# A change to a kernel

A Trainium2 kernel in raw Bass. Each change is traced through the code before it is run; then its result is given, and at the end why.

## The inputs

From the reference program:

~~~python
kernel_name = 'mk_flamingo_gated_d2_seqx_r4_1937d4'
~~~

The reference program's inputs, by name, type and shape:

~~~text
x: float32 [16, 256, 256]
ctx_1024: float32 [16, 77, 256]
mask_1x1xSxS2_fk0: float32 [1, 1, 256, 77]
mask_BxS2_bf0: bool [16, 77]
g_xattn: float32 [2]
g_ffn: float32 [2]
L0_xattn_Wq: float32 [256, 256]
L0_xattn_bq: float32 [256]
L0_xattn_Wk: float32 [256, 256]
L0_xattn_bk: float32 [256]
L0_xattn_Wv: float32 [256, 256]
L0_xattn_bv: float32 [256]
L0_xattn_Wp: float32 [256, 256]
L0_xattn_bp: float32 [256]
L0_ffn_gate_w: float32 [8, 256]
L0_ffn_w1: float32 [8, 256, 256]
L0_ffn_b1: float32 [8, 256]
L0_ffn_w2: float32 [8, 256, 256]
L0_ffn_b2: float32 [8, 256]
L0_ffn_w3: float32 [8, 256, 256]
L0_ffn_b3: float32 [8, 256]
L0_ffn_sw1: float32 [256, 256]
L0_ffn_sb1: float32 [256]
L0_ffn_sw2: float32 [256, 256]
L0_ffn_sb2: float32 [256]
L0_ffn_sw3: float32 [256, 256]
L0_ffn_sb3: float32 [256]
L1_xattn_Wq: float32 [256, 256]
L1_xattn_bq: float32 [256]
L1_xattn_Wk: float32 [256, 256]
L1_xattn_bk: float32 [256]
L1_xattn_Wv: float32 [256, 256]
L1_xattn_bv: float32 [256]
L1_xattn_Wo: float32 [256, 256]
L1_xattn_bo: float32 [256]
L1_xattn_ln1_g: float32 [256]
L1_xattn_ln1_b: float32 [256]
L1_xattn_W1: float32 [256, 1024]
L1_xattn_b1: float32 [1024]
L1_xattn_W2: float32 [1024, 256]
L1_xattn_b2: float32 [256]
L1_xattn_ln2_g: float32 [256]
L1_xattn_ln2_b: float32 [256]
L1_ffn_ln1_g: float32 [256]
L1_ffn_ln1_b: float32 [256]
L1_ffn_w1: float32 [1024, 256]
L1_ffn_b1: float32 [1024]
L1_ffn_ln2_g: float32 [1024]
L1_ffn_ln2_b: float32 [1024]
L1_ffn_w2: float32 [256, 1024]
L1_ffn_b2: float32 [256]
~~~

## The kernel

This version passes the check below. Parts that the changes do not touch are left out, as marked.

~~~python
import numpy as np
from contextlib import ExitStack
import concourse.bass as bass
from concourse import mybir
from concourse.alu_op_type import AluOpType as ALU
F32 = mybir.dt.float32
F32R = mybir.dt.float32r
U8 = mybir.dt.uint8
U32 = mybir.dt.uint32
I32 = mybir.dt.int32
ACT = mybir.ActivationFunctionType
AX = mybir.AxisListType
P = 128
BATCH, SEQ, DIM = 16, 256, 256
CTX = 77
CTXP = CTX + 1
HEADS, HD = 16, 16
EXPERTS = 8
KC = DIM // P
TILES = BATCH * SEQ // P
BT = SEQ // P
# ... lines 22 to 26 left out
MT = 4
MB = TILES // MT
MN = MT * P
HID = 1024
HC = HID // P
EPS = 1e-5
MASKED = -1e30
MATRIX = KC * DIM
# ... lines 35 to 58 left out
    first = chunk * P // CTXP
# ... lines 60 to 70 left out
def after(engine, semaphore, value):
    if not (isinstance(value, int) and value <= 0):
        engine.wait_ge(semaphore, value)
class Block:
    def __init__(self, n, parity, half, base=0):
        self.n, self.z, self.half, self.base = n, parity, half, base
        self.count = n + base
    def next(self):
        return Block(self.n + 1, 1 - self.z, self.half + self.z, self.base)
    def last(self):
        return Block(self.n - 1, 1 - self.z, self.half - (1 - self.z), self.base)
def paired_blocks(engine, count, body, base=0, reach=1):
# ... lines 83 to 129 left out
def flamingo_kernel(nc, d, out, stages=4):
# ... lines 131 to 135 left out
    with root:
        def sb(scope, name, shape, dt=F32):
            return scope.enter_context(nc.sbuf_tensor("s_" + name, shape, dt))
        def sem(name):
            return root.enter_context(nc.semaphore(name))
# ... lines 141 to 149 left out
        gates = sb(root, "gates", [P, 4])
# ... lines 151 to 162 left out
        class AttentionSignals:
# ... lines 164 to 167 left out
            small_in = sem("a_small_in")
            bias_round = sem("a_bias_round")
            bias_split = sem("a_bias_split")
# ... lines 171 to 178 left out
            bn_done = sem("a_bn_done")
            ln_stats = sem("a_ln_stats")
            ln_eps = sem("a_ln_eps")
            ln_rstd = sem("a_ln_rstd")
            ln_done = sem("a_ln_done")
# ... lines 184 to 206 left out
            o_split = sem("a_o_split")
            y_ps = sem("a_y_ps")
            y_done = sem("a_y_done")
            mixed = sem("a_mixed")
# ... lines 211 to 222 stand in the diff
                self.bias_raw = sb(scope, n + "bias_raw", [1, DIM])
                self.bias_hi = sb(scope, n + "bias_hi", [1, DIM], F32R)
                self.bias_lo = sb(scope, n + "bias_lo", [1, DIM], F32R)
                self.bq, self.bk = COL_BQ[stage], COL_BK[stage]
# ... lines 227 to 231 left out
                self.x_hi = sb(scope, n + "x_hi", [P, KC, SEQ], F32R)
                self.x_lo = sb(scope, n + "x_lo", [P, KC, SEQ], F32R)
# ... lines 234 to 253 left out
                if stage == 0:
                    self.mask_raw = sb(scope, n + "mask_raw", [P, BT, CTXP])
                    self.mask = sb(scope, n + "mask", [P, BT, CTXP], F32R)
# ... lines 257 to 263 stand in the diff
                    self.mask = sb(scope, n + "mask", [1, BATCH, CTXP], F32R)
                self.scores = PSUM[:, 0:4, :].rearrange("p (b c) n -> p b c n", b=2)
                self.prob_t_ps = PSUM[:, 4:6, :].rearrange("p c (h n) -> p (c h) n", n=P)[:, 0:PC]
                self.o_ps = PSUM[:, 6, 0:HPC * VW].rearrange("p (h n) -> p h n", n=VW)
                self.o_t_bank = PSUM[:, 6, :]
# ... lines 269 to 275 stand in the diff
                    if s == 1:
# ... lines 277 to 283 stand in the diff
                dve.wait_ge(a.mixed, 2 * b.n + 2)
            def ln_stats(b):
                if a.stage == 0:
                    dve.wait_ge(a.x_in[b.z], 16 * (b.half + 1))
                for t in range(BT):
                    last = dve.bn_stats(a.stats[:, t, :], x[:, bass.ds(BT * b.n + t, 1), :])
                last.then_inc(a.bn_done, 1)
            def ln_aggregate(b):
                if isinstance(b.n, int):
                    dve.wait_ge(a.bn_done, b.count + 1)
                for t in range(BT):
                    last = dve.bn_aggr(a.mv[:, t, :], a.stats[:, t, :])
                last.then_inc(a.ln_stats, 1)
            def ln_apply(b):
                dve.wait_ge(a.ln_rstd, b.count + 1)
# ... lines 299 to 304 left out
                last.then_inc(a.ln_done, 1)
            def x_residue(b):
                dve.wait_ge(a.x_round, b.count + 1)
                dve.tensor_tensor(a.x_lo[:].rearrange("p k n -> p (k n)"), a.misc,
                                  a.x_hi[:].bitcast(F32).rearrange("p k n -> p (k n)"),
                                  ALU.subtract).then_inc(a.x_split, 1)
# ... lines 311 to 317 left out
            def keys_values(b):
# ... lines 319 to 323 left out
                dve.tensor_tensor(a.v[b.z][:, :, 0:HD],
                                  a.misc[0:CTXP, DIM:2 * DIM].rearrange("p (h n) -> p h n", n=HD),
                                  a.bv[:].rearrange("p (h n) -> p h n", n=HD),
                                  ALU.add).then_inc(a.kv_done, 1)
# ... lines 328 to 352 left out
            def residual(b):
# ... lines 354 to 358 left out
                else:
                    kept = z_kept[:, bass.ds(BT * b.n, BT), :]
                    dve.wait_ge(a.ln_kept, b.n + 1)
                    dve.tensor_tensor(kept, y, kept, ALU.add).then_inc(a.y_done, 1)
            dve.wait_ge(consts_done, 1)
            dve.wait_ge(gates_done, 1)
            dve.wait_ge(a.small_in, 32 * (a.stage + 1))
# ... lines 366 to 374 left out
            def body(b, behind, ahead):
# ... lines 376 to 390 left out
                if ahead:
                    x_residue(b.next())
# ... lines 393 to 398 left out
                score_max(b, 3)
                normalise(b, 1)
                if behind:
# ... lines 402 to 407 stand in the diff
            residual(final)
        def attention_on_scalar(act, a):
            def x_rounded(b):
                act.wait_ge(a.xt_ps, b.count + 1)
                after(act, a.q_ps, b.count)
                act.activation(a.x_hi[:].rearrange("p k n -> p (k n)"), a.misc, ACT.Copy).then_inc(a.x_round, 1)
            def q_rounded(b):
                act.wait_ge(a.q_ps, b.count + 1)
                for m in range(KC):
                    last = act.activation(a.q_hi[b.z][:, m, :], a.misc[:, m * SEQ:(m + 1) * SEQ], ACT.Identity,
                                          bias=cols[:, a.bq + m:a.bq + m + 1])
                last.then_inc(a.q_round, 1)
            def exponential(b, j):
                act.wait_ge(a.scores_read, UNITS * b.count + j + 1)
                act.activation(a.prob[j % 2], a.prob[j % 2], ACT.Exp,
                               scale=HD ** -0.5).then_inc(a.exp_done, 1)
            def transposed(b, j):
# ... lines 425 to 427 left out
                act.activation(a.prob_t[j % 2][:], a.prob_t_ps, ACT.Copy).then_inc(a.pt_done, 1)
            def o_rounded(b):
                act.wait_ge(a.ot_ps, b.count + 1)
                act.activation(a.o_hi[:].rearrange("p k n -> p (k n)"), a.o_t_bank, ACT.Copy).then_inc(a.o_round, 1)
# ... lines 432 to 591 left out
        def attention_on_gpsimd(pool, a, z_kept, side_job):
            def split_context(b):
# ... lines 594 to 597 left out
                pool.tensor_tensor(a.ctx_lo[b.z][:], a.ctx[b.z][:], a.ctx_hi[b.z][:].bitcast(F32),
                                   ALU.subtract).then_inc(a.ctx_split, 1)
            def inverse_std(b):
                pool.wait_ge(a.ln_stats, b.count + 1)
                after(pool, a.ln_done, b.count)
                pool.tensor_tensor(a.var_eps[:], a.mv[:, :, 1], eps_tile[:, 0:BT], ALU.add).then_inc(a.ln_eps, 1)
                pool.wait_ge(a.ln_eps, b.count + 1)
                pool.tensor_tensor(a.rstd[:], a.var_eps[:], neghalf[:, 0:BT], ALU.pow).then_inc(a.ln_rstd, 1)
            def keep_query(b):
                pool.wait_ge(a.ln_done, b.count + 1)
                pool.tensor_tensor(z_kept[:, bass.ds(BT * b.n, BT), :], a.xn[:], one([P, BT, DIM]),
                                   ALU.mult).then_inc(a.ln_kept, 1)
            def diagonal_keys(b):
# ... lines 611 to 613 left out
                pool.tensor_tensor(a.k_rest[:], a.k[:], a.k_round[:].bitcast(F32),
                                   ALU.subtract).then_inc(a.k_residue, 1)
                pool.wait_ge(a.k_residue, b.count + 1)
                hm = headmask[:].unsqueeze(2).broadcast_to([P, HPC, CTXP])
                for part, kd in ((a.k, a.kd_hi), (a.k_rest, a.kd_lo)):
                    for m in range(KC):
                        last = pool.tensor_tensor(kd[b.z][:, m], part[:, m, :].unsqueeze(1).broadcast_to([P, HPC, CTXP]),
# ... lines 621 to 646 stand in the diff
            def body(b, behind, ahead):
                if ahead > 1 and a.stage == 1:
                    slots_of(b.next().next())
                if ahead:
                    inverse_std(b.next())
                if ahead > 1 and a.stage == 1:
                    fetch(b.next().next())
                if ahead:
                    diagonal_keys(b.next())
                    if a.stage == 1:
# ... lines 657 to 661 left out
        class TokenSignals:
            bn_done = sem("t_bn_done")
            ln_stats = sem("t_ln_stats")
            ln_rstd = sem("t_ln_rstd")
            ln_done = sem("t_ln_done")
# ... lines 667 to 669 left out
        class Mixture(TokenSignals):
            def __init__(self, scope):
# ... lines 672 to 771 left out
        def mixture_on_sync(sp, m):
# ... lines 773 to 783 left out
            sorted_x, sorted_y = (d[n].rearrange("(t p) c -> p t c", p=P) for n in ("sorted_x", "sorted_y"))
# ... lines 785 to 903 left out
        def mixture_on_vector(dve, m):
            def ln_stats(b):
# ... lines 906 to 912 left out
            def ln_apply(b):
                dve.wait_ge(m.ln_rstd, 2 * (b.n + 1))
                for t in range(MT):
                    xt = x[:, bass.ds(MT * b.n + t, 1), :].rearrange("p o c -> p (o c)")
# ... lines 917 to 1008 left out
            rows = 2 * EXPERTS
# ... lines 1010 to 1024 left out
            def add(b):
# ... lines 1026 to 1043 left out
            def x_residue(g, j):
                dve.wait_ge(m.t_round, SHARED + GROUP * g.n + j + 1)
                dve.tensor_tensor(m.x_lo[j % 2][:, :, 0:P], m.xt_bank[:, :, 0:P], m.x_hi[j % 2][:, :, 0:P].bitcast(F32),
                                  ALU.subtract).then_inc(m.t_split, 1)
# ... lines 1048 to 1064 left out
        def mixture_on_tensor(pe, m):
# ... lines 1066 to 1160 left out
            def down(g, j, w):
# ... lines 1162 to 1164 left out
                pe.wait_ge(m.y_done, SHARED + n)
# ... lines 1166 to 1168 left out
            pe.wait_ge(m.bias_split, 1)
# ... lines 1170 to 1182 left out
            for j in (GROUP - 2, GROUP - 1):
                down(final_group, j, weights(final_group, j))
        class ParameterSignals(TokenSignals):
            small_in = sem("p_small_in")
# ... lines 1187 to 1215 stand in the diff
                self.base = BATCH
                self.const_done = sem("f_const_done")
                self.y_sum = sem("f_y_sum")
                self.bn2_done = sem("f_bn2_done")
                self.agg2_done = sem("f_agg2_done")
                self.ln2_stats = sem("f_ln2_stats")
                self.agg1_done = sem("f_agg1_done")
                self.ln2_rstd = sem("f_ln2_rstd")
                self.out_scaled = sem("f_out_scaled")
                self.out_ready = sem("f_out_ready")
                self.x_done = sem("f_x_done")
                self.x1_scaled = sem("f_x1_scaled")
                self.up_done = sem("f_up_done")
                self.gelu_done = sem("f_gelu_done")
# ... lines 1230 to 1249 stand in the diff
                    act.wait_ge(f.up_done, at + 1)
                    after(act, f.h_split, at - 3)
                    act.activation(f.h[m % 4][:], f.up_ps[:, m % 4], ACT.Gelu,
                                   bias=cols[:, COL_FB1 + m:COL_FB1 + m + 1]).then_inc(f.gelu_done, 1)
                    act.wait_ge(f.gelu_done, at + 1)
                    act.activation(f.h_hi[m % 4][:], f.h[m % 4][:], ACT.Copy).then_inc(f.h_round, 1)
                    if m == HC - 1 and ahead:
                        x_rounded(b.next())
                if not ahead:
# ... lines 1259 to 1265 stand in the diff
            def norm_2(b):
                pool.wait_ge(f.ln2_stats, b.n + 1)
                pool.tensor_tensor(f.rstd2[:], f.var2[:], neghalf[:, 0:MT], ALU.pow).then_inc(f.ln2_rstd, 1)
            norm_1(Block(0, 0, 0, f.base))
            def body(b, behind, ahead):
                for m in range(HC):
                    at = HC * b.n + m
# ... lines 1273 to 1275 left out
                        norm_1(b.next())
                    pool.wait_ge(f.h_round, at + 1)
                    pool.tensor_tensor(f.h_lo[m % 4][:], f.h[m % 4][:], f.h_hi[m % 4][:].bitcast(F32),
                                       ALU.subtract).then_inc(f.h_split, 1)
# ... lines 1280 to 1310 stand in the diff
                                  ALU.subtract).then_inc(f.x_split, 1)
            def sums(b):
                dve.wait_ge(f.y_ps, b.n + 1)
                if isinstance(b.n, int):
# ... lines 1315 to 1317 left out
                dve.tensor_tensor(f.y[:].rearrange("p t c -> p (t c)"), f.y_ps_bank.rearrange("p b n -> p (b n)"),
                                  f.x1[b.z][:].rearrange("p t c -> p (t c)"), ALU.add).then_inc(f.y_sum, 1)
                dve.wait_ge(f.y_sum, b.n + 1)
                for t in range(MT):
                    last = dve.bn_stats(f.stats2[:, t, :], f.y[:, t])
                last.then_inc(f.bn2_done, 1)
            def aggregate_2(b, covered):
                if not covered:
                    dve.wait_ge(f.bn2_done, b.n + 1)
                for t in range(MT):
                    last = dve.bn_aggr(f.mv2[:, t, :], f.stats2[:, t, :])
                last.then_inc(f.agg2_done, 1)
                dve.wait_ge(f.agg2_done, b.n + 1)
                dve.tensor_scalar(f.var2[:], f.mv2[:, :, 1], EPS, None, ALU.add).then_inc(f.ln2_stats, 1)
            def apply_2(b):
                for t in range(MT):
                    last = dve.scalar_tensor_tensor(f.y[:, t], f.y[:, t], f.mv2[:, t, 0:1], f.out_g[:], ALU.subtract, ALU.mult)
# ... lines 1335 to 1337 left out
                for t in range(MT):
                    last = dve.scalar_tensor_tensor(f.y[:, t], f.y[:, t], f.rstd2[:, t:t + 1], f.out_b[:], ALU.mult, ALU.add)
                last.then_inc(f.out_ready, 1)
            def residual(b):
# ... lines 1342 to 1368 stand in the diff
                if not behind:
                    ternary_weights_on_vector(dve, w)
                if ahead:
                    x_residue(b.next())
# ... lines 1373 to 1376 left out
            sums(final)
# ... lines 1378 to 1380 left out
        def ffn_on_tensor(pe, f):
            w1 = [both[:, 0:KC * HID].rearrange("p (k n) -> p k n", k=KC) for both in (ffn_hi, ffn_lo)]
            w2 = [both[:, KC * HID:].rearrange("p (k n) -> p k n", k=HC) for both in (ffn_hi, ffn_lo)]
            def transpose_x(b):
                pe.wait_ge(f.ln_done, b.count + 1)
# ... lines 1386 to 1390 left out
            def up(b, m):
# ... lines 1392 to 1394 left out
                product(pe, f.up_ps[:, m % 4], [(w1[0][:, k, part], w1[1][:, k, part], f.x_hi[b.z][:, k], f.x_lo[b.z][:, k])
                                                for k in range(KC)]).then_inc(f.up_done, 1)
            def down(b, m):
                if m == 0:
                    after(pe, f.y_sum, b.n)
                    for half in range(2):
                        for n, part in enumerate((f.bias_hi, f.bias_lo)):
# ... lines 1402 to 1404 left out
                pe.wait_ge(f.h_split, HC * b.n + m + 1)
                for t in range(MT):
                    part = slice(t * P, (t + 1) * P)
                    last = product(pe, f.y_ps_bank[:, t // 2, t % 2 * DIM:(t % 2 + 1) * DIM],
                                   [(f.h_hi[m % 4][:, part], f.h_lo[m % 4][:, part], w2[0][:, m], w2[1][:, m])],
                                   start=False, stop=m == HC - 1)
# ... lines 1411 to 1426 stand in the diff
                down(b, HC - 2)
                down(b, HC - 1)
            paired_blocks(pe, MB, body, f.base)
        class Ternary(ParameterSignals):
            def __init__(self, scope):
                self.raw = sb(scope, "t_raw", [P, 2, TER_COLS])
                self.code = sb(scope, "t_code", [P, 2, TER_COLS], F32R)
                self.rows_hi = sb(scope, "t_rows_hi", [P, 2, HC, P], F32R)
                self.rows_lo = sb(scope, "t_rows_lo", [P, 2, HC, P], F32R)
                self.sums = sb(scope, "t_sums", [P, 2])
                self.size = sb(scope, "t_size", [P, 2])
                self.scale = sb(scope, "t_scale", [P, 2])
                self.gate = sb(scope, "t_gate", [P, 1])
                self.neg_gate = sb(scope, "t_neg_gate", [P, 1])
                self.base = BATCH + MB
                self.raw_in = sem("r_raw_in")
                self.sums_done = sem("r_sums_done")
                self.total_ps = sem("r_total_ps")
                self.size_done = sem("r_size_done")
                self.code_done = sem("r_code_done")
                self.scale_done = sem("r_scale_done")
                self.bias_scaled = sem("r_bias_scaled")
                self.rows_round = sem("r_rows_round")
                self.rows_split = sem("r_rows_split")
                self.rows_ps = sem("r_rows_ps")
                self.rows_done = sem("r_rows_done")
                self.agg1_done = sem("r_agg1_done")
                self.xk_ps = sem("r_xk_ps")
                self.x_affine = sem("r_x_affine")
                self.up_done = sem("r_up_done")
                self.gelu_done = sem("r_gelu_done")
                self.gh_done = sem("r_gh_done")
                self.bn2_done = sem("r_bn2_done")
                self.agg2_done = sem("r_agg2_done")
                self.norm_step = sem("r_norm_step")
                self.rg_done = sem("r_rg_done")
                self.ht_ps = sem("r_ht_ps")
                self.h_round = sem("r_h_round")
                self.h_split = sem("r_h_split")
                self.y_ps = sem("r_y_ps")
                self.centred = sem("r_centred")
                self.x_shift = sem("r_x_shift")
                self.x_done = sem("r_x_done")
            def work_buffers(self, work):
                two, four = range(2), range(4)
# ... lines 1472 to 1502 left out
        def ternary_weights_on_tensor(pe, w):
            pe.wait_ge(w.sums_done, 1)
            pe.matmul(w.total, ones[:], w.sums[:], start=True, stop=True).then_inc(w.total_ps, 1)
# ... lines 1506 to 1536 left out
        def ternary_on_scalar(act, w):
# ... lines 1538 to 1543 left out
            def x_affine(b, k):
# ... lines 1545 to 1547 left out
                act.activation(w.xa[:, k], w.xt_bank, ACT.Identity, scale=cols[:, COL_G1 + k:COL_G1 + k + 1],
                               bias=cols[:, COL_T1 + k:COL_T1 + k + 1]).then_inc(w.x_affine, 1)
# ... lines 1550 to 1552 left out
            def gelu(b, t):
# ... lines 1554 to 1557 left out
                act.activation(w.h[t % 2][:], w.up_ps[:, t % 2].rearrange("p b n -> p (b n)"), ACT.Gelu,
                               scale=w.size[:, 0:1]).then_inc(w.gelu_done, 1)
            def rounded(b, t):
# ... lines 1561 to 1563 left out
                act.activation(w.h_hi[t % 2][:], w.ht_bank.rearrange("p b (k n) -> p (b k) n", n=P),
                               ACT.Copy).then_inc(w.h_round, 1)
# ... lines 1566 to 1583 left out
        def ternary_on_gpsimd(pool, w):
            pool.wait_ge(f.x_done, MB)
            def inverse_std(b):
                pool.wait_ge(w.ln_stats, b.count + 1)
                pool.tensor_tensor(w.rstd1[:], w.var1[:], neghalf[:, 0:MT], ALU.pow).then_inc(w.ln_rstd, 1)
# ... lines 1589 to 1593 left out
            def norm_2(b, t):
                at = MT * b.n + t
                pool.wait_ge(w.agg2_done, at + 1)
                pool.tensor_tensor(w.var2[t][:], w.mv2[t][:, 1:2], eps_tile[:, 0:1], ALU.add).then_inc(w.norm_step, 1)
                pool.wait_ge(w.norm_step, 2 * at + 1)
                pool.tensor_tensor(w.rstd2[t][:], w.var2[t][:], neghalf[:, 0:1], ALU.pow).then_inc(w.norm_step, 1)
                pool.wait_ge(w.norm_step, 2 * at + 2)
                pool.tensor_tensor(w.rg[t][:], w.rstd2[t][:], w.neg_gate[:], ALU.mult).then_inc(w.rg_done, 1)
            def shift(b):
                pool.wait_ge(w.ln_done, b.count + 1)
                xb = x[:, bass.ds(MT * b.n, MT), :]
                pool.tensor_tensor(xb, xb, w.shift_row[:].unsqueeze(1).broadcast_to([P, MT, DIM]),
                                   ALU.add).then_inc(w.x_shift, 1)
            inverse_std(Block(0, 0, 0, w.base))
            pool.wait_ge(w.small_in, 80)
            pool.wait_ge(w.rows_done, 2)
            def body(b, behind, ahead):
                for t in range(MT):
                    scale_h(b, t)
                    if t == 1 and ahead:
                        inverse_std(b.next())
                    norm_2(b, t)
# ... lines 1616 to 1618 left out
        def ternary_on_vector(dve, w):
            def stats_1(b):
                for t in range(MT):
                    last = dve.bn_stats(w.stats1[:, t, :], x[:, bass.ds(MT * b.n + t, 1), :])
                last.then_inc(w.bn_done, 1)
            def aggregate_1(b):
                if isinstance(b.n, int):
                    dve.wait_ge(w.bn_done, b.count + 1)
                for t in range(MT):
                    last = dve.bn_aggr(w.mv1[:, t, :], w.stats1[:, t, :])
                last.then_inc(w.agg1_done, 1)
                dve.wait_ge(w.agg1_done, b.n + 1)
                dve.tensor_scalar(w.var1[:], w.mv1[:, :, 1], 1.0 + EPS, EPS * EPS, ALU.mult, ALU.add).then_inc(w.ln_stats, 1)
            def apply_1(b):
                dve.wait_ge(w.ln_rstd, b.count + 1)
                after(dve, w.xk_ps, KC * b.n)
                for t in range(MT):
                    last = dve.tensor_scalar(w.xn[:, t, :], x[:, bass.ds(MT * b.n + t, 1), :].rearrange("p o c -> p (o c)"),
                                             w.mv1[:, t, 0:1], w.rstd1[:, t:t + 1], ALU.subtract, ALU.mult)
                last.then_inc(w.ln_done, 1)
            def x_residue(b):
                dve.wait_ge(w.x_round, b.count + 1)
                dve.tensor_tensor(w.x_lo[b.z][:], w.xa[:], w.x_hi[b.z][:].bitcast(F32), ALU.subtract).then_inc(w.x_split, 1)
# ... lines 1642 to 1647 left out
            def aggregate_2(b, t):
                if isinstance(b.n, int):
                    dve.wait_ge(w.bn2_done, MT * b.n + t + 1)
                dve.bn_aggr(w.mv2[t][:], w.stats2[t][:].rearrange("p c s -> p (c s)")).then_inc(w.agg2_done, 1)
            def residue(b, t):
                dve.wait_ge(w.h_round, MT * b.n + t + 1)
                dve.tensor_tensor(w.h_lo[t % 2][:], w.ht_bank.rearrange("p b (k n) -> p (b k) n", n=P),
                                  w.h_hi[t % 2][:].bitcast(F32), ALU.subtract).then_inc(w.h_split, 1)
            def residual(b, t):
# ... lines 1657 to 1660 left out
                dve.scalar_tensor_tensor(w.y[:], w.mean_row[:], w.mv2[t][:, 0:1], w.y_bank, ALU.mult,
                                         ALU.subtract).then_inc(w.centred, 1)
                dve.wait_ge(w.centred, at + 1)
                if t == 0:
                    dve.wait_ge(w.x_shift, b.n + 1)
                xt = x[:, bass.ds(at, 1), :].rearrange("p o c -> p (o c)")
                dve.scalar_tensor_tensor(xt, w.y[:], w.rg[t][:], xt, ALU.mult, ALU.add).then_inc(w.x_done, 1)
            dve.wait_ge(f.x_done, MB)
            first = Block(0, 0, 0, w.base)
            stats_1(first)
            aggregate_1(first)
            dve.wait_ge(w.small_in, 80)
            dve.wait_ge(w.scale_done, 1)
            dve.tensor_scalar(w.b1[:], w.b1[:], w.scale[0:1, 0:1], None, ALU.mult).then_inc(w.bias_scaled, 1)
            dve.wait_ge(w.rows_ps, 1)
            dve.tensor_copy(w.mean_row[:], w.rows_ps_bank[:, 0])
            dve.tensor_scalar(w.shift_row[:], w.b2[:], gates[:, 3:4], None, ALU.mult).then_inc(w.rows_done, 1)
            apply_1(first)
            dve.wait_ge(w.rows_done, 1)
            dve.scalar_tensor_tensor(w.shift_row[:], w.rows_ps_bank[:, 1], w.gate[:], w.shift_row[:], ALU.mult,
                                     ALU.add).then_inc(w.rows_done, 1)
            dve.wait_ge(w.bias_round, 2)
            dve.tensor_tensor(w.b1_lo[:], w.b1[:], w.b1_hi[:].bitcast(F32), ALU.subtract).then_inc(w.bias_split, 1)
            x_residue(first)
            def body(b, behind, ahead):
                for t in range(MT):
                    if t == 2 and ahead:
                        apply_1(b.next())
                    if t == 3 and ahead:
                        x_residue(b.next())
# ... lines 1691 to 1709 left out
        def ternary_on_tensor(pe, w):
            w1 = w.code[:, 0].rearrange("p (k n) -> p k n", k=KC)
            w2 = w.code[:, 1].rearrange("p (k n) -> p k n", k=HC)
            def transpose_x(b, k):
                if k == 0:
                    pe.wait_ge(w.ln_done, b.count + 1)
# ... lines 1716 to 1757 left out
            pe.wait_ge(w.bias_split, 2)
# ... lines 1759 to 1785 left out
        a0 = Attention(0, early_scope)
        early_scope.close()
        mix_scope = root.enter_context(ExitStack())
        mix = Mixture(mix_scope)
        mix_scope.close()
        layer1_scope = root.enter_context(ExitStack())
# ... lines 1792 to 1802 stand in the diff
        side_in = [sem(f"side_in{z}") for z in range(2)]
        side_round = sem("side_round")
        side_split = sem("side_split")
# ... lines 1806 to 1810 left out
        def _(sp):
            def load(a, b):
                if a.stage == 0:
                    after(sp, a.x_in[b.z], 16 * b.half)
                    sp.dma_start(tiles(b), x_dram[:, bass.ds(BT * b.n, BT), :]).then_inc(a.x_in[b.z], 16)
                after(sp, a.ctx_split, b.count - 1)
                sp.dma_start(a.ctx[b.z][:], ctx_dram[bass.ds(b.n, 1)].rearrange("o p k n -> p (o k) n")).then_inc(a.ctx_in[b.z], 16)
# ... lines 1818 to 1824 left out
            def load_moe(b):
                after(sp, side_split, b.count - 1)
                sp.dma_start(moe_raw[b.z][:], d["moe_w"][:, bass.ds(b.n * MOE_CHUNK, MOE_CHUNK)]).then_inc(side_in[b.z], 16)
# ... lines 1828 to 1885 left out
        def _(pool):
# ... lines 1887 to 1911 left out
            def split_ffn(b):
# ... lines 1913 to 1916 left out
                pool.tensor_tensor(ffn_lo[:, part], ffn_raw[b.z][:], ffn_hi[:, part].bitcast(F32),
                                   ALU.subtract).then_inc(side_split, 1)
            if stages > 2:
                pool.wait_ge(mix.y_done, SHARED + SORTED)
# ... lines 1921 to 1929 left out
        def _(act):
            act.dma_start(a0.w_raw[:, 1], d["wa0"][:, 1]).then_inc(a0.w_in[1], 16)
            act.dma_start(a0.w_raw[:, 2], d["wa0"][:, 2]).then_inc(a0.w_in[2], 16)
            act.dma_start(cols[:], d["cols"]).then_inc(consts_in, 16)
            act.dma_start(a0.bv[:], d["bv"][0].partition_broadcast(CTXP)).then_inc(a0.small_in, 16)
            act.dma_start(a0.w_raw[:, 0], d["wa0"][:, 0]).then_inc(a0.w_in[0], 16)
            act.dma_start(a0.bias_raw[:], d["bias"][0:1]).then_inc(a0.small_in, 16)
            act.dma_start(gates_raw[:], d["gates"].partition_broadcast(P)).then_inc(consts_in, 16)
            act.wait_ge(pool_const, 5)
            act.dma_start(a0.mask_raw[:, :, 0:CTX], d["mask_q"].rearrange("(t p) n -> p t n", p=P)).then_inc(a0.mask_in, 16)
            act.dma_start(a0.w_raw[:, 3], d["wa0"][:, 3]).then_inc(a0.w_in[3], 16)
            for n, i in enumerate(WA_ORDER):
                act.wait_ge(a0.w_in[i], 16)
                act.activation(a0.w_hi[:, i].rearrange("p k n -> p (k n)"), a0.w_raw[:, i], ACT.Copy).then_inc(a0.w_round, 1)
                if n == 0:
                    act.wait_ge(consts_in, 32)
                    act.wait_ge(a0.small_in, 32)
                    act.activation(a0.bias_hi[:], a0.bias_raw[:], ACT.Copy).then_inc(a0.bias_round, 1)
                    act.activation(gates[:], gates_raw[:], ACT.Tanh).then_inc(gates_done, 1)
# ... lines 1949 to 1951 left out
            if stages > 2:
                act.wait_ge(mix.y_done, SHARED + SORTED)
                for i in WA_ORDER:
                    act.dma_start(a1.w_raw[:, i], d["wa1"][:, i]).then_inc(a1.w_in[i], 16)
# ... lines 1956 to 1961 stand in the diff
                    if n == 0:
                        act.wait_ge(a1.small_in, 64)
                        act.activation(a1.bias_hi[:], a1.bias_raw[:], ACT.Copy).then_inc(a1.bias_round, 1)
                attention_on_scalar(act, a1)
# ... lines 1966 to 1970 left out
        def _(dve):
            dve.wait_ge(pool_const, 9)
            dve.tensor_copy(a0.ident[:], ident[:]).then_inc(a0.y_done, 1)
            dve.tensor_copy(ones_r[:], ones[:]).then_inc(consts_done, 1)
            dve.wait_ge(a0.bias_round, 1)
            dve.tensor_tensor(a0.bias_lo[:], a0.bias_raw[:], a0.bias_hi[:].bitcast(F32), ALU.subtract).then_inc(a0.bias_split, 1)
            for n, i in enumerate(WA_ORDER):
                dve.wait_ge(a0.w_round, n + 1)
                dve.tensor_tensor(a0.w_lo[:, i].rearrange("p k n -> p (k n)"), a0.w_raw[:, i],
                                  a0.w_hi[:, i].bitcast(F32).rearrange("p k n -> p (k n)"), ALU.subtract).then_inc(a0.w_split, 1)
            dve.wait_ge(a0.mask_in, 16)
            dve.tensor_scalar(a0.mask[:], a0.mask_raw[:], 0.0, MASKED, ALU.is_equal, ALU.mult).then_inc(a0.mask_done, 1)
            attention_on_vector(dve, a0, None)
            if stages > 1:
                mixture_on_vector(dve, mix)
            if stages > 2:
                dve.wait_ge(mix.y_done, SHARED + SORTED)
                dve.wait_ge(a1.bias_round, 2)
                dve.tensor_tensor(a1.bias_lo[:], a1.bias_raw[:], a1.bias_hi[:].bitcast(F32), ALU.subtract).then_inc(a1.bias_split, 1)
                for n, i in enumerate(WA_ORDER):
                    dve.wait_ge(a1.w_round, 4 + n + 1)
                    dve.tensor_tensor(a1.w_lo[:, i].rearrange("p k n -> p (k n)"), a1.w_raw[:, i],
                                      a1.w_hi[:, i].bitcast(F32).rearrange("p k n -> p (k n)"), ALU.subtract).then_inc(a1.w_split, 1)
                dve.wait_ge(a1.mask_in, 32)
                dve.wait_ge(a1.v_ones, 4)
# ... lines 1996 to 2002 stand in the diff
                ternary_on_vector(dve, w)
        @block.tensor
        def _(pe):
# ... lines 2006 to 2008 left out
            if stages > 2:
                attention_on_tensor(pe, a1)
# ... lines 2011 to 2025 left out
~~~

## The check

Each version is built for the chip and then run in the instruction-level simulator with its race detector on. The run must end, and the outputs must be finite and agree with the reference within bounds. A version can fail by a data race, a semaphore race, a deadlock, NaN or inf, wrong values, a read of memory that it has not written, or a refusal by the build. The simulator fills memory that was never written with NaN and refuses most reads of bytes that still belong to an earlier tile.

## Change 1, to the kernel above

~~~diff
--- before.py
+++ after.py
@@ -211,12 +211,12 @@
             slot_copied = sem("a_slot_copied")
             mask_cast = sem("a_mask_cast")
         class Attention(AttentionSignals):
-            def __init__(self, stage, scope, sums=None):
+            def __init__(self, stage, scope, sums=None, w_raw=None):
                 self.stage = stage
                 self.base = BATCH * stage
                 n = f"a{stage}_"
                 two = range(2)
-                self.w_raw = sb(scope, n + "w_raw", [P, 4, MATRIX])
+                self.w_raw = w_raw if stage else sb(scope, n + "w_raw", [P, 4, MATRIX])
                 self.w_hi = sb(scope, n + "w_hi", [P, 4, KC, DIM], F32R)
                 self.w_lo = sb(scope, n + "w_lo", [P, 4, KC, DIM], F32R)
                 self.bv = sb(scope, n + "bv", [CTXP, DIM])
@@ -257,7 +257,7 @@
                     self.ident = sb(scope, n + "ident", [P, P], F32R)
                 else:
                     self.slot = [sb(scope, n + f"slot{z}", [P, BT, 2], U32) for z in two]
-                    self.rows = [sb(scope, n + f"rows{z}", [P, BT, 2, DIM]) for z in two]
+                    self.rows = sb(scope, n + "rows", [P, BT, 2, DIM])
                     self.mask_u8 = sb(scope, n + "mask_u8", [1, BATCH, CTX], U8)
                     late_sums = sums[0:1, TILES // 2:, :].rearrange("p t c -> p (t c)")
                     self.mask_raw = late_sums[:, 0:BATCH * CTXP].rearrange("p (b n) -> p b n", n=CTXP)
@@ -269,7 +269,7 @@
                 self.misc = PSUM[:, 7, :]
         def tiles(b):
             return x[:, bass.ds(BT * b.n, BT), :]
-        def attention_on_vector(dve, a, z_kept):
+        def attention_on_vector(dve, a, z_kept, before_end=None):
             def mixed(b):
                 dve.wait_ge(a.rows_in[b.z], 16 * 2 * BT * (b.half + 1))
                 for s in range(2):
@@ -277,7 +277,7 @@
                         dve.wait_ge(a.mixed, 2 * b.n + 1)
                     for t in range(BT):
                         xt = x[:, bass.ds(BT * b.n + t, 1), :].rearrange("p o c -> p (o c)")
-                        last = dve.scalar_tensor_tensor(xt, a.rows[b.z][:, t, s, :],
+                        last = dve.scalar_tensor_tensor(xt, a.rows[:, t, s, :],
                                                         weight[:, bass.ds(BT * b.n + t, 1), s:s + 1].rearrange("p o c -> p (o c)"),
                                                         xt, ALU.mult, ALU.add)
                     last.then_inc(a.mixed, 1)
@@ -402,6 +402,8 @@
                     residual(b.last())
             paired_blocks(dve, BATCH, body, a.base)
             final = Block(BATCH - 1, 1, (BATCH - 2) // 2, a.base)
+            if before_end:
+                before_end()
             normalise(final, 2)
             normalise(final, 3)
             o_residue(final)
@@ -621,26 +623,28 @@
                                                   hm, ALU.mult)
                 last.then_inc(a.kd_done, 1)
             def slots_of(b):
-                after(pool, a.mixed, 2 * (b.n - 1))
+                after(pool, a.mixed, 2 * b.n)
                 pool.tensor_copy(a.slot[b.z][:], slots[:, bass.ds(BT * b.n, BT), :]).then_inc(a.slot_copied, 1)
                 pool.wait_ge(a.slot_copied, b.n + 1)
             def fetch(b):
                 for t in range(BT):
                     for s in range(2):
-                        pool.indirect_dma_start(a.rows[b.z][:, t, s, :], None, d["sorted_y"],
+                        pool.indirect_dma_start(a.rows[:, t, s, :], None, d["sorted_y"],
                                                 bass.IndirectOffsetOnAxis(ap=a.slot[b.z][:, t, s:s + 1], axis=0)).then_inc(a.rows_in[b.z], 16)
             first = Block(0, 0, 0, a.base)
             if a.stage == 1:
-                for b in (first, first.next()):
-                    slots_of(b)
-                    fetch(b)
+                slots_of(first)
+                fetch(first)
             for z in range(2):
                 pool.memset(a.v[z][:], 1.0)
                 pool.memset(a.pairs[z][:], 0.0)
                 pool.memset(a.v_diagonal[z][:], 0.0).then_inc(a.v_ones, 1)
             split_context(first)
+            if a.stage == 1:
+                slots_of(first.next())
             inverse_std(first)
             if a.stage == 1:
+                fetch(first.next())
                 keep_query(first)
             diagonal_keys(first)
             split_context(first.next())
@@ -1187,29 +1191,13 @@
             bias_round = sem("p_bias_round")
             bias_split = sem("p_bias_split")
         class FeedForward(ParameterSignals):
-            def __init__(self, scope):
-                two, four = range(2), range(4)
-                self.norms = sb(scope, "f_norms", [P, 4, DIM])
-                self.out_g = sb(scope, "f_out_g", [P, DIM])
-                self.out_b = sb(scope, "f_out_b", [P, DIM])
-                self.bias_raw = sb(scope, "f_bias_raw", [1, DIM])
-                self.bias_hi = sb(scope, "f_bias_hi", [1, DIM], F32R)
-                self.bias_lo = sb(scope, "f_bias_lo", [1, DIM], F32R)
+            def __init__(self, scope, w_raw):
+                self.norm1 = sb(scope, "f_norm1", [P, 2, DIM])
                 self.stats1 = sb(scope, "f_stats1", [P, MT, 6])
-                self.stats2 = sb(scope, "f_stats2", [P, MT, 6])
                 self.mv1 = sb(scope, "f_mv1", [P, MT, 2])
-                self.mv2 = sb(scope, "f_mv2", [P, MT, 2])
                 self.var1 = sb(scope, "f_var1", [P, MT])
-                self.var2 = sb(scope, "f_var2", [P, MT])
                 self.rstd1 = sb(scope, "f_rstd1", [P, MT])
-                self.rstd2 = sb(scope, "f_rstd2", [P, MT])
-                self.x1 = [sb(scope, f"f_x1{z}", [P, MT, DIM]) for z in two]
-                self.y = sb(scope, "f_y", [P, MT, DIM])
-                self.x_hi = [sb(scope, f"f_x_hi{z}", [P, KC, MN], F32R) for z in two]
-                self.x_lo = [sb(scope, f"f_x_lo{z}", [P, KC, MN], F32R) for z in two]
-                self.h = [sb(scope, f"f_h{z}", [P, MN]) for z in four]
-                self.h_hi = [sb(scope, f"f_h_hi{z}", [P, MN], F32R) for z in four]
-                self.h_lo = [sb(scope, f"f_h_lo{z}", [P, MN], F32R) for z in four]
+                self.x1 = [w_raw[:, KC * z:KC * (z + 1)].rearrange("p i (k c) -> p (i k) c", k=KC) for z in range(2)]
                 self.up_ps = PSUM[:, 0:4, :]
                 self.y_ps_bank = PSUM[:, 4:6, :]
                 self.xt_bank = PSUM[:, 6:8, :]
@@ -1230,20 +1218,38 @@
                 self.h_round = sem("f_h_round")
                 self.h_split = sem("f_h_split")
                 self.y_ps = sem("f_y_ps")
+            def later_buffers(self, scope):
+                two, four = range(2), range(4)
+                self.norm2 = sb(scope, "f_norm2", [P, 2, DIM])
+                self.out_g = sb(scope, "f_out_g", [P, DIM])
+                self.out_b = sb(scope, "f_out_b", [P, DIM])
+                self.bias_raw = sb(scope, "f_bias_raw", [1, DIM])
+                self.bias_hi = sb(scope, "f_bias_hi", [1, DIM], F32R)
+                self.bias_lo = sb(scope, "f_bias_lo", [1, DIM], F32R)
+                self.stats2 = sb(scope, "f_stats2", [P, MT, 6])
+                self.mv2 = sb(scope, "f_mv2", [P, MT, 2])
+                self.var2 = sb(scope, "f_var2", [P, MT])
+                self.rstd2 = sb(scope, "f_rstd2", [P, MT])
+                self.y = sb(scope, "f_y", [P, MT, DIM])
+                self.x_hi = [sb(scope, f"f_x_hi{z}", [P, KC, MN], F32R) for z in two]
+                self.x_lo = [sb(scope, f"f_x_lo{z}", [P, KC, MN], F32R) for z in two]
+                self.h = [sb(scope, f"f_h{z}", [P, MN]) for z in four]
+                self.h_hi = [sb(scope, f"f_h_hi{z}", [P, MN], F32R) for z in four]
+                self.h_lo = [sb(scope, f"f_h_lo{z}", [P, MN], F32R) for z in four]
         def ffn_on_scalar(act, f):
-            act.wait_ge(a1.y_done, 2 * BATCH + 1)
-            act.wait_ge(side_split, 2 * BATCH)
-            act.dma_start(f.norms[:].rearrange("p r c -> p (r c)"),
-                          d["norms"].rearrange("r c -> (r c)").partition_broadcast(P)).then_inc(f.small_in, 16)
-            act.dma_start(f.bias_raw[:], d["bias"][2:3]).then_inc(f.small_in, 16)
-            act.wait_ge(f.small_in, 32)
-            act.activation(f.bias_hi[:], f.bias_raw[:], ACT.Copy).then_inc(f.bias_round, 1)
-            act.activation(f.out_g[:], f.norms[:, 2], ACT.Copy, scale=gates[:, 1:2])
-            act.activation(f.out_b[:], f.norms[:, 3], ACT.Copy, scale=gates[:, 1:2]).then_inc(f.const_done, 1)
             def x_rounded(b):
                 act.wait_ge(f.xt_ps, b.count + 1)
                 act.activation(f.x_hi[b.z][:], f.xt_bank, ACT.Copy).then_inc(f.x_round, 1)
+            act.wait_ge(a1.y_done, 2 * BATCH + 1)
+            act.wait_ge(side_split, 2 * BATCH)
+            act.dma_start(f.bias_raw[:], d["bias"][2:3]).then_inc(f.small_in, 16)
+            act.dma_start(f.norm2[:].rearrange("p r c -> p (r c)"),
+                          d["norms"][2:4].rearrange("r c -> (r c)").partition_broadcast(P)).then_inc(f.small_in, 16)
             x_rounded(Block(0, 0, 0, f.base))
+            act.wait_ge(f.small_in, 48)
+            act.activation(f.bias_hi[:], f.bias_raw[:], ACT.Copy).then_inc(f.bias_round, 1)
+            act.activation(f.out_g[:], f.norm2[:, 0], ACT.Copy, scale=gates[:, 1:2])
+            act.activation(f.out_b[:], f.norm2[:, 1], ACT.Copy, scale=gates[:, 1:2]).then_inc(f.const_done, 1)
             def body(b, behind, ahead):
                 for m in range(HC):
                     at = HC * b.n + m
@@ -1259,7 +1265,6 @@
                     ternary_rows_on_scalar(act, w)
             paired_blocks(act, MB, body, f.base)
         def ffn_on_gpsimd(pool, f):
-            pool.wait_ge(f.const_done, 1)
             def norm_1(b):
                 pool.wait_ge(f.ln_stats, b.count + 1)
                 pool.tensor_tensor(f.rstd1[:], f.var1[:], neghalf[:, 0:MT], ALU.pow).then_inc(f.ln_rstd, 1)
@@ -1280,31 +1285,37 @@
             paired_blocks(pool, MB, body, f.base)
             final = Block(MB - 1, 1, (MB - 2) // 2, f.base)
             norm_2(final)
+        def stats_1(dve, f, b):
+            for t in range(MT):
+                last = dve.bn_stats(f.stats1[:, t, :], z_sum[:, bass.ds(MT * b.n + t, 1), :])
+            last.then_inc(f.bn_done, 1)
+        def aggregate_1(dve, f, b):
+            if isinstance(b.n, int):
+                dve.wait_ge(f.bn_done, b.count + 1)
+            for t in range(MT):
+                last = dve.bn_aggr(f.mv1[:, t, :], f.stats1[:, t, :])
+            last.then_inc(f.agg1_done, 1)
+            dve.wait_ge(f.agg1_done, b.n + 1)
+            dve.tensor_scalar(f.var1[:], f.mv1[:, :, 1], EPS, None, ALU.add).then_inc(f.ln_stats, 1)
+        def apply_1(dve, f, b):
+            after(dve, f.y_sum, b.n - 1)
+            for t in range(MT):
+                last = dve.scalar_tensor_tensor(f.x1[b.z][:, t, :], z_sum[:, bass.ds(MT * b.n + t, 1), :].rearrange("p o c -> p (o c)"),
+                                                f.mv1[:, t, 0:1], f.norm1[:, 0], ALU.subtract, ALU.mult)
+            last.then_inc(f.x1_scaled, 1)
+            dve.wait_ge(f.x1_scaled, b.n + 1)
+            dve.wait_ge(f.ln_rstd, b.count + 1)
+            for t in range(MT):
+                last = dve.scalar_tensor_tensor(f.x1[b.z][:, t, :], f.x1[b.z][:, t, :], f.rstd1[:, t:t + 1], f.norm1[:, 1],
+                                                ALU.mult, ALU.add)
+            last.then_inc(f.ln_done, 1)
+        def ffn_first_norm_on_vector(dve, f):
+            dve.wait_ge(f.small_in, 16)
+            first = Block(0, 0, 0, f.base)
+            stats_1(dve, f, first)
+            aggregate_1(dve, f, first)
+            apply_1(dve, f, first)
         def ffn_on_vector(dve, f):
-            def stats_1(b):
-                for t in range(MT):
-                    last = dve.bn_stats(f.stats1[:, t, :], z_sum[:, bass.ds(MT * b.n + t, 1), :])
-                last.then_inc(f.bn_done, 1)
-            def aggregate_1(b):
-                if isinstance(b.n, int):
-                    dve.wait_ge(f.bn_done, b.count + 1)
-                for t in range(MT):
-                    last = dve.bn_aggr(f.mv1[:, t, :], f.stats1[:, t, :])
-                last.then_inc(f.agg1_done, 1)
-                dve.wait_ge(f.agg1_done, b.n + 1)
-                dve.tensor_scalar(f.var1[:], f.mv1[:, :, 1], EPS, None, ALU.add).then_inc(f.ln_stats, 1)
-            def apply_1(b):
-                after(dve, f.y_sum, b.n - 1)
-                for t in range(MT):
-                    last = dve.scalar_tensor_tensor(f.x1[b.z][:, t, :], z_sum[:, bass.ds(MT * b.n + t, 1), :].rearrange("p o c -> p (o c)"),
-                                                    f.mv1[:, t, 0:1], f.norms[:, 0], ALU.subtract, ALU.mult)
-                last.then_inc(f.x1_scaled, 1)
-                dve.wait_ge(f.x1_scaled, b.n + 1)
-                dve.wait_ge(f.ln_rstd, b.count + 1)
-                for t in range(MT):
-                    last = dve.scalar_tensor_tensor(f.x1[b.z][:, t, :], f.x1[b.z][:, t, :], f.rstd1[:, t:t + 1], f.norms[:, 1],
-                                                    ALU.mult, ALU.add)
-                last.then_inc(f.ln_done, 1)
             def x_residue(b):
                 dve.wait_ge(f.x_round, b.count + 1)
                 dve.tensor_tensor(f.x_lo[b.z][:], f.xt_bank, f.x_hi[b.z][:].bitcast(F32),
@@ -1342,27 +1353,23 @@
                 dve.wait_ge(f.out_ready, b.n + 1)
                 xb = x[:, bass.ds(MT * b.n, MT), :]
                 dve.tensor_tensor(xb, xb, f.y[:], ALU.add).then_inc(f.x_done, 1)
+            first = Block(0, 0, 0, f.base)
+            x_residue(first)
             dve.wait_ge(f.bias_round, 1)
             dve.tensor_tensor(f.bias_lo[:], f.bias_raw[:], f.bias_hi[:].bitcast(F32), ALU.subtract).then_inc(f.bias_split, 1)
-            dve.wait_ge(a1.y_done, 2 * BATCH + 1)
             dve.wait_ge(f.const_done, 1)
-            first = Block(0, 0, 0, f.base)
-            stats_1(first)
-            aggregate_1(first)
-            apply_1(first)
-            x_residue(first)
             def body(b, behind, ahead):
                 if behind:
                     sums(b.last())
                 if ahead:
                     if behind:
                         dve.wait_ge(f.bn2_done, b.n)
-                    stats_1(b.next())
+                    stats_1(dve, f, b.next())
                 if behind:
                     aggregate_2(b.last(), ahead)
                 if ahead:
-                    aggregate_1(b.next())
-                    apply_1(b.next())
+                    aggregate_1(dve, f, b.next())
+                    apply_1(dve, f, b.next())
                 if behind:
                     apply_2(b.last())
                     residual(b.last())
@@ -1411,16 +1418,19 @@
                 if m == HC - 1:
                     last.then_inc(f.y_ps, 1)
             pe.wait_ge(side_split, 2 * BATCH)
-            pe.wait_ge(f.bias_split, 1)
+            pe.wait_ge(a1.y_done, 2 * BATCH + 1)
             transpose_x(Block(0, 0, 0, f.base))
             def body(b, behind, ahead):
                 up(b, 0)
                 up(b, 1)
                 for m in range(2, HC):
                     up(b, m)
+                    if m == 2 and not behind:
+                        pe.wait_ge(f.bias_split, 1)
                     down(b, m - 2)
+                    if m == HC - 3 and not behind:
+                        ternary_weights_on_tensor(pe, w)
                 if not behind:
-                    ternary_weights_on_tensor(pe, w)
                     pe.wait_ge(w.size_done, 1)
                 if ahead:
                     transpose_x(b.next())
@@ -1792,11 +1802,13 @@
         z_sum = sb(layer1_scope, "z_sum", [P, TILES, DIM])
         ffn_hi = sb(layer1_scope, "ffn_hi", [P, FFN_COLS], F32R)
         ffn_lo = sb(layer1_scope, "ffn_lo", [P, FFN_COLS], F32R)
+        a1_w_raw = sb(layer1_scope, "a1_w_raw", [P, 4, MATRIX])
+        f = FeedForward(layer1_scope, a1_w_raw)
         att1_scope = layer1_scope.enter_context(ExitStack())
         ffn_raw = [sb(att1_scope, f"ffn_raw{z}", [P, FFN_CHUNK]) for z in range(2)]
-        a1 = Attention(1, att1_scope, z_sum)
+        a1 = Attention(1, att1_scope, z_sum, a1_w_raw)
         att1_scope.close()
-        f = FeedForward(layer1_scope)
+        f.later_buffers(layer1_scope)
         w = Ternary(layer1_scope)
         layer1_scope.close()
         w.work_buffers(root)
@@ -1956,6 +1968,8 @@
                 act.dma_start(a1.bv[:], d["bv"][1].partition_broadcast(CTXP)).then_inc(a1.small_in, 16)
                 act.dma_start(a1.bias_raw[:], d["bias"][1:2]).then_inc(a1.small_in, 16)
                 act.dma_start(a1.mask_u8[:], d["mask_k"]).then_inc(a1.mask_in, 16)
+                act.dma_start(f.norm1[:].rearrange("p r c -> p (r c)"),
+                              d["norms"][0:2].rearrange("r c -> (r c)").partition_broadcast(P)).then_inc(f.small_in, 16)
                 for n, i in enumerate(WA_ORDER):
                     act.wait_ge(a1.w_in[i], 32)
                     act.activation(a1.w_hi[:, i].rearrange("p k n -> p (k n)"), a1.w_raw[:, i], ACT.Copy).then_inc(a1.w_round, 1)
@@ -1996,7 +2010,7 @@
                 dve.tensor_copy(a1.mask_raw[:, :, 0:CTX], a1.mask_u8[:]).then_inc(a1.mask_cast, 1)
                 dve.wait_ge(a1.mask_cast, 1)
                 dve.tensor_scalar(a1.mask[:], a1.mask_raw, MASKED, None, ALU.mult).then_inc(a1.mask_done, 1)
-                attention_on_vector(dve, a1, z_sum)
+                attention_on_vector(dve, a1, z_sum, lambda: ffn_first_norm_on_vector(dve, f))
             if stages > 3:
                 ffn_on_vector(dve, f)
             if stages == 4:
~~~

### Trace

1. The diff, in order.
 - `Attention.__init__`: stage 1 takes `w_raw` from outside. `rows` becomes one buffer instead of two.
 - `attention_on_vector`: `rows` loses its parity index, and `before_end` is called ahead of `normalise(final, 2)`.
 - gpsimd attention: `slots_of` waits `a.mixed` at `2 * b.n`; the second fetch moves behind `inverse_std(first)`.
 - `FeedForward`: buffers are split into early and later ones, `x1` becomes a view of `w_raw`, and `norms` becomes `norm1` and `norm2`.
 - `ffn_on_scalar`: `bias_raw` and `norm2` DMAs, then `x_rounded`, then a wait for 48.
 - `ffn_on_gpsimd`: the wait on `const_done` goes.
 - `ffn_on_vector`: the first norm moves into `ffn_first_norm_on_vector`; `x_residue(first)` comes first.
 - `ffn_on_tensor`: waits on `y_done`, a later `bias_split` wait, and ternary weights at m = HC - 3.
 - Allocation order changes, a `norm1` DMA is added on act, and the lambda is passed in.

2. Single `rows`: can a fetch overwrite rows still being read? `mixed(b)` raises `a.mixed` by 2. `slots_of(b)` now waits 2·b.n. For b = 1 it waits 2, so `mixed(0)` has finished; for b = 2 it waits 4; for b = 15 it waits 30. The fetch follows on the same queue. The slot of parity z is rewritten only after `mixed(b-1)`, which implies the gathers of b-2 landed. The buffer is protected.

3. Does that stricter wait make a cycle? Before `slots_of(1)` the pool has issued fetch 0, the memsets (`v_ones` 4) and `split_context(first)`. Vector needs `v_ones` 4 and rows of block 0 for `mixed(0)`, both issued ahead. In the body for b = 0, `slots_of(2)` needs `mixed(1)`, whose rows were fetched before the loop. The pool's next step, `inverse_std(1)`, needs `ln_stats(1)`, which uses the mixed rows anyway. The first lines of the body of `split_context` are left out, but no printed line closes a cycle.

4. `x1` over `w_raw`: shape [P, 2, 512] becomes [P, 4, 256], so z = 0 takes matrices 0 and 1, and z = 1 takes 2 and 3. The last readers of `w_raw` are act's `w_hi` copies and vector's `w_lo` subtractions. The vector subtractions wait `a1.w_round`, then the whole attention follows before `apply_1`. No reader is left.

5. The early norm: who writes `norm1`, and is the wait for 16 unambiguous? The `norm1` DMA adds 16 to `f.small_in`. The other two are issued by act after `a1.y_done` reaches 33, which needs `residual(final)` on vector, later than the wait for 16. Only `norm1` can meet it. `z_sum` tiles 0 to 3 come from blocks 0 and 1, finished many cross-engine handshakes earlier. `ln_rstd` 17 comes from `norm_1` on the pool, after its attention loop, which prepares nothing that waits on the final half. `y_sum` at -1 is skipped by `after`.

6. Removed waits. The later buffers lie over the attention scope. PE waits `y_done` 33 and `side_split`; act waits both before writing `x_hi`; vector writes `x_lo` after `x_round`; the pool writes `h_lo` after `h_round` and `rstd2` after `ln2_stats`. Each is downstream of `y_done` 33. `bias_split` is awaited at m = 2, before `down(b, 0)` reads the bias. PSUM banks 6 and 7 are written by PE only after its `y_done` wait. All are covered.

7. Space: two parities of `rows` cost 8192 bytes, one costs 4096, while `norm1` adds 2048 and four small tiles about 160 bytes. During attention the use falls. Afterwards 8192 bytes of `w_raw` replace 8192 bytes of `x1`, and norms are 4096 in both versions. There is no growth.

8. `ternary_weights_on_tensor` moves to m = 5. It waits `w.sums_done`; the producer and the bank of `w.total` are in lines left out, so nothing is concluded.

9. Counting `small_in` to its end. `class ParameterSignals(TokenSignals)` has `small_in = sem("p_small_in")` in the class body, evaluated once. `FeedForward` and `Ternary` both inherit it, and no printed line of `Ternary.__init__` replaces it. The sharing is confirmed by `bias_round` and `bias_split`: the feed-forward waits for 1, the ternary part for 2. So `f.small_in` and `w.small_in` are one semaphore.

10. In the kernel before the change the feed-forward gives 16 for `norms` and 16 for `bias_raw`, so 32. Vector and pool wait `w.small_in` at 80, so the ternary part accounts for 80 - 32 = 48: three DMAs of 16. After the change the feed-forward gives `norm1`, `bias_raw` and `norm2`, so 48; its own wait was raised from 32 to 48. The total is now 96. Is either wait for 80 changed? The diff touches neither `dve.wait_ge(w.small_in, 80)` nor `pool.wait_ge(w.small_in, 80)`.

11. What 80 now means: 48 plus 32, two of three ternary loads. The ternary issue lines are left out, but the inferred count of three follows from 80 in passing code. The Trainium skill's page on DMA says completion is not FIFO per issuing engine and that DMAs sharing a semaphore can fill each other's counts, even partially. So any pair, or a mix of partial increments, meets 80. Vector then scales `w.b1` and reads `w.b2`, and the pool starts on broadcasts and gates, with one load not guaranteed to have landed.

12. Does a later wait cover it? `scale_done` and `rows_ps` concern scale and rows, not the third load. No printed wait names 96. The miscount is a wait that different increments can satisfy, and a possible data race on the small parameter tile sits behind it.

13. Weighing: the row buffer, the aliased `x1` and the early norm all hold. The stale 80 is structural, present on every schedule because three unordered DMAs feed a wait that needs two. The detector should meet the ambiguous wait at or before the unordered read, so the forecast is a semaphore race, with a plain data race as the nearest alternative.

Verdict before the run: it fails with a semaphore race (chance of passing: 9 in 100).

### Result

The version failed with a semaphore race.

~~~text
SemaphoreRace: DVE (I-4908) waits for semaphore $167 p_small_in >= 80, which can be met by Activation (I-2953) (incremented it to 64), Activation (I-2954) (incremented it to 80) and also by Activation (I-2954) (incremented it to 80), Activation (I-2955) (incremented it to 96): on hardware the wait may pass after either.
~~~

## Trying a fix

Steps 9 to 11 found it. The message's `p_small_in` is the shared `small_in`; I-4908 on DVE is `dve.wait_ge(w.small_in, 80)`. With 48 from the feed-forward, increments to 64, 80 and 96 are the three ternary loads, so both waits, vector's and the pool's, must name 96.

~~~diff
--- before.py
+++ after.py
@@ -1616,5 +1616,5 @@
                                    ALU.add).then_inc(w.x_shift, 1)
             inverse_std(Block(0, 0, 0, w.base))
-            pool.wait_ge(w.small_in, 80)
+            pool.wait_ge(w.small_in, 96)
             pool.wait_ge(w.rows_done, 2)
             def body(b, behind, ahead):
@@ -1680,5 +1680,5 @@
             stats_1(first)
             aggregate_1(first)
-            dve.wait_ge(w.small_in, 80)
+            dve.wait_ge(w.small_in, 96)
             dve.wait_ge(w.scale_done, 1)
             dve.tensor_scalar(w.b1[:], w.b1[:], w.scale[0:1, 0:1], None, ALU.mult).then_inc(w.bias_scaled, 1)
~~~

The message shows the count reaching 96, so a wait for 96 is met only when all three ternary loads have landed, and it cannot deadlock. No instruction or buffer is added. What remains is a left-out line that also waits for `small_in`, or a second fault behind the first, such as the moved `ternary_weights_on_tensor` or the removed waits. The trace found the printed parts of those covered, so a pass is likelier than not. Chance of passing: 77 in 100.

The patched version passed the check.

The pass confirms both waits at 96 together; no run tested either hunk alone, and the patched version was not run on a chip. The patch cures the fault and keeps the whole change, with no order beyond what the old wait for the full sum gave. The forecast's "The trace found the printed parts of those covered" is false for the moved `ternary_weights_on_tensor`: step 8 says "nothing is concluded". No other printed wait on `small_in` needs mending.

## Why change 1 failed

A wait for a count protects its loads only if every increment that it does not count is ordered after it, or after those that it does. Before the change 80 was the full sum of the shared semaphore, so it left no increment uncounted. The change left 80 one load short of the sum, with nothing that orders the late loads among themselves.

A chip would be exposed too: by the Trainium skill's DMA page, completion is not FIFO per issuing engine. After the wait vector uses `w.b1` and `w.b2`, and a tile whose DMA is still in flight could be read stale; which tile each late DMA fills is not printed. No run on a chip is shown, so wrong output there was not observed.

The trace in hindsight. Steps 9 to 11 decided it, and hold. The third load, inferred there from a count because its lines were left out, is confirmed by the message.

Step 7 holds: `w_raw` is [P, 4, 512] in fp32, 8192 bytes per partition, and two `x1` tiles of 4 × 256 × 4 bytes are also 8192. During attention the use falls by 4096 - 2048 - 160 = 1888 bytes per partition.

Step 4 is false where it says that "the whole attention follows before `apply_1`": `before_end` runs ahead of `normalise(final, 2)`, so the end of the final block comes after it. Its conclusion stands, since the `w_lo` subtractions, which wait for act's `w_hi` copies, precede the attention loop on vector.

Steps 3 and 8 met left-out lines. The patched version's pass settles those doubts, and the space and aliasing doubts, for the simulator.

To carry over. When a change adds, removes or splits increments of a semaphore that several phases share, recount the total and compare every wait on it, including those in later phases under another object's name. Here the sharing was through a class attribute.
